# A change to a kernel

A Trainium2 kernel in raw Bass. Each change is traced through the code before it is run; then its result is given, and at the end why.

## The inputs

From the reference program:

~~~python
kernel_name = 'mk_seq_postln_d1_jaxref_r8_3d4cdb'
~~~

The reference program's inputs, by name, type and shape:

~~~text
L0_attn_hidden_states: float32 [4, 256, 512]
L0_attn_qkv_w: float32 [12288, 512]
L0_attn_out_w: float32 [512, 4096]
L0_attn_gate_w: float32 [4096, 512]
L0_attn_norm_w: float32 [4096]
L0_ffn_base_W: float32 [512, 512]
L0_ffn_base_b: float32 [512]
L0_ffn_router_W: float32 [15, 512]
L0_ffn_router_b: float32 [15]
L0_ffn_A: float32 [8, 16, 512]
L0_ffn_B: float32 [8, 512, 16]
L0_ffn_expert_map: int32 [15]
~~~

## The kernel

This version passes the check below. Parts that the changes do not touch are left out, as marked.

~~~python
import numpy as np
import concourse.bass as bass
from concourse import mybir
from concourse.alu_op_type import AluOpType as ALU
from contextlib import ExitStack
FP32 = mybir.dt.float32
FP32R = mybir.dt.float32r
I32 = mybir.dt.int32
ACT = mybir.ActivationFunctionType
AX = mybir.AxisListType
P = 128
BATCH, SEQ, HID = 4, 256, 512
TOK = BATCH * SEQ
TT = TOK // P
HEADS, BLOCK = 32, 32
KT = HID // P
HG = 4
GROUPS = HEADS // HG
W = 512
SC = SEQ + P
# ... lines 21 to 49 stand in the diff
            return ctx.enter_context(nc.sbuf_tensor(name, shape, dt))
        def sem(name):
            return ctx.enter_context(nc.semaphore(name))
        raw = sb("raw", [P, RAW, W])
        wh = sb("wh", [P, AHEAD, W], FP32R)
        wl = sb("wl", [P, AHEAD, W], FP32R)
        xh = sb("xh", [P, KT, TOK], FP32R)
        xl = sb("xl", [P, KT, TOK], FP32R)
        qh = sb("qh", [P, TOK], FP32R)
        ql = sb("ql", [P, TOK], FP32R)
        kh = sb("kh", [P, TOK], FP32R)
        kl = sb("kl", [P, TOK], FP32R)
# ... lines 62 to 65 left out
        yh = sb("yh", [P, HG, TOK], FP32R)
        yl = sb("yl", [P, HG, TOK], FP32R)
        sig = sb("sig", [P, 2, W])
        gate = sb("gate", [P, 2, W])
        sfull = sb("sfull", [P, 2, SC])
        sq = sb("sq", [P, 2, W])
        sqacc = sb("sqacc", [P, 2, W])
        acc = sb("acc", [P, TT, HID])
        dec = sb("dec", [P, 2, SC])
        nw = sb("nw", [P, HEADS])
        ident = sb("ident", [P, P])
        ones = sb("ones", [P, 2])
        rw = sb("rw", [P, KT, RANK])
        rh = sb("rh", [P, KT, RANK], FP32R)
        rl = sb("rl", [P, KT, RANK], FP32R)
# ... lines 81 to 101 stand in the diff
        ps = ctx.enter_context(nc.psum_tensor("ps", [P, 8, W], FP32))
        PROJ_B, S_B, AO_B = 0, 4, 6
        raw_in = [sem(f"raw_in{i}") for i in range(RAW)]
        dec_in = [sem(f"dec_in{i}") for i in range(2)]
        const_in = sem("const_in")
        stored = [sem(f"stored{t}") for t in range(TT)]
        split_hi, split_lo = sem("split_hi"), sem("split_lo")
        router_hi, router_lo = sem("router_hi"), sem("router_lo")
        proj_done, sig_done, silu_full = sem("proj_done"), sem("sig_done"), sem("silu_full")
        silu_hi, silu_lo, gate_done = sem("silu_hi"), sem("silu_lo"), sem("gate_done")
        s_done, s_full, s_hi, s_lo = sem("s_done"), sem("s_full"), sem("s_hi"), sem("s_lo")
# ... lines 113 to 119 stand in the diff
        ffn_done, ffn_read, out_ready = sem("ffn_done"), sem("ffn_read"), sem("out_ready")
        dve_step = sem("dve_step")
        block = ctx.enter_context(nc.Block())
        def half(i):
            return slice(i * W, i * W + W)
        def tile(t):
            return slice(t * P, t * P + P)
        def f32(ap):
# ... lines 128 to 145 stand in the diff
                    sp.wait_ge(split_lo, g * NCH + (m0 - RAW + 1))
                    src = stream[bass.ds(g * NCH + m0, 1), :, :].rearrange("a p n -> p (a n)")
                    sp.dma_start(raw[:, m0 % RAW, :], src).then_inc(raw_in[m0 % RAW], 16)
            for t in range(TT):
                m = NSTREAM + t
# ... lines 151 to 157 stand in the diff
                sp.dma_start(out[tile(t), :], acc[:, t, :]).then_inc(stored[t], 16)
            for t in range(TT):
                sp.wait_ge(stored[t], 16)
# ... lines 161 to 172 stand in the diff
                src = decay[bass.ds(h, 1), :, :].rearrange("a p n -> p (a n)")
# ... lines 174 to 183 stand in the diff
                    .then_inc(split_hi, 1)
            def front(g, i):
                n = silu_no(i)
                act.wait_ge(proj_done, g * NPROJ + (i + 1))
                if n >= 2 or not isinstance(g, int):
                    act.wait_ge(silu_lo, g * NSILU + (n - 1))
                nc.scalar.activation(sig[:, n % 2, :], ps[:, PROJ_B + i % 4, :], ACT.Sigmoid).then_inc(sig_done, 1)
            def back(g, i, dst):
                n = silu_no(i)
                act.wait_ge(silu_full, g * NSILU + (n + 1))
                nc.scalar.activation(dst, sig[:, n % 2, :], ACT.Copy).then_inc(silu_hi, 1)
            def gate_half(g, s, e):
                i = GJOB[s] + e
                act.wait_ge(proj_done, g * NPROJ + (i + 1))
# ... lines 198 to 205 stand in the diff
                r = (s - 1) % HG
                for e in range(2):
# ... lines 208 to 212 left out
                for e in range(2):
                    act.wait_ge(y_full, g * (2 * HG) + (2 * (s - 1) + e + 1))
                    nc.scalar.activation(yh[:, r, half(e)], gate[:, e, :], ACT.Copy).then_inc(y_hi, 1)
            def group(g, first):
                for s in range(HG):
                    q, k = QJOB[s], KJOB[s]
# ... lines 219 to 226 stand in the diff
                        for t in range(TT):
# ... lines 228 to 254 stand in the diff
            for m in range(XCH + AHEAD):
                arrived(act, 0, m)
                nc.scalar.activation(split_dst(m, xh, wh), raw[:, m % RAW, :], ACT.Copy)\
                    .then_inc(split_hi, 1)
            act.wait_ge(const_in, CONSTS * 16)
            nc.scalar.activation(rh[:, :, :], rw[:, :, :], ACT.Copy).then_inc(router_hi, 1)
            group(0, True)
# ... lines 262 to 285 stand in the diff
        def _(dve):
            def minus(dst, full, hi):
                return nc.vector.tensor_tensor(dst, full, f32(hi), ALU.subtract)
            def split_chunk(g, u):
                dve.wait_ge(split_hi, g * NCH + (XCH + AHEAD + u + 1))
                minus(wl[:, u % AHEAD, :], raw[:, (XCH + AHEAD + u) % RAW, :], wh[:, u % AHEAD, :])\
                    .then_inc(split_lo, 1)
            def front(g, i):
                n = silu_no(i)
                dve.wait_ge(sig_done, g * NSILU + (n + 1))
                nc.vector.tensor_tensor(sig[:, n % 2, :], ps[:, PROJ_B + i % 4, :], sig[:, n % 2, :], ALU.mult)\
                    .then_inc(silu_full, 1)
            def back(g, i, hi, lo):
                n = silu_no(i)
                dve.wait_ge(silu_hi, g * NSILU + (n + 1))
                minus(lo, sig[:, n % 2, :], hi).then_inc(silu_lo, 1)
            def mask(g, s, b):
                n = s * BATCH + b
                if n >= 2 or not isinstance(g, int):
                    dve.wait_ge(s_lo, g * (HG * BATCH) + (n - 1))
                dve.wait_ge(s_done, g * (HG * BATCH) + (n + 1))
                nc.vector.tensor_tensor(sfull[:, b % 2, :], ps[:, S_B + b % 2, 0:SC], dec[:, s % 2, :], ALU.mult)\
                    .then_inc(s_full, 1)
            def scores_lo(g, s, b):
                dve.wait_ge(s_hi, g * (HG * BATCH) + (s * BATCH + b + 1))
# ... lines 311 to 322 stand in the diff
                    a = 2 * (s - 1) + e
                    dve.wait_ge(sq_done, g * (2 * HG) + (a + 1))
                    dve.wait_ge(gate_done, g * NGATE + (a + 1))
                    h = g * HG + (s - 1)
                    scale = nw[:, h:h + 1] if isinstance(h, int) else nw[:, bass.ds(h, 1)]
# ... lines 328 to 337 left out
            def output(g, t):
                dve.wait_ge(o_done, g * TT + (t - TT + 1))
                dve.wait_ge(o_added, g * TT + (t + 1 - TT))
                nc.vector.tensor_tensor(acc[:, t, :], acc[:, t, :], ps[:, AO_B + t % 2, :], ALU.add)\
                    .then_inc(o_added, 1)
            def group(g, first):
                for s in range(HG):
                    q, k = QJOB[s], KJOB[s]
# ... lines 346 to 353 stand in the diff
                    if s > 0 or not first:
                        attention(g, s)
                    if s == 0:
                        for t in range(TT):
# ... lines 358 to 379 stand in the diff
            for m in range(XCH + AHEAD):
                dve.wait_ge(split_hi, m + 1)
                minus(split_dst(m, xl, wl), raw[:, m % RAW, :], split_dst(m, xh, wh)).then_inc(split_lo, 1)
# ... lines 383 to 389 left out
            steps = [0]
            def link(ins):
# ... lines 392 to 507 stand in the diff
                nc.tensor.matmul(dst, wt[0], mv_[0], start=start, stop=False)
                nc.tensor.matmul(dst, wt[0], mv_[1], start=False, stop=False)
                return nc.tensor.matmul(dst, wt[1], mv_[0], start=False, stop=stop)
            def chunk_ready(g, n):
                pe.wait_ge(split_lo, g * NCH + (XCH + n + 1))
            def bank_free(g, i):
                j, back = (i - 4, 0) if i >= 4 else (i - 4 + NPROJ, 1)
                if back and isinstance(g, int):
                    return
                if PROJ[j] == "g":
# ... lines 518 to 527 stand in the diff
            def both_halves(g, i, c):
                chunk_ready(g, c)
                project(g, i, c, 0)
                project(g, i + 1, c, 1)
            def values(g):
                for k in range(KT):
                    chunk_ready(g, VCH + k)
                for t in range(TT):
                    i = VJOB + t
                    bank_free(g, i)
                    for k in range(KT):
                        r = (VCH + k) % AHEAD
# ... lines 540 to 548 stand in the diff
                    q0 = b * SEQ
                    mm3(ps[:, S_B + b % 2, 0:SEQ], (kh[:, q0:q0 + P], kl[:, q0:q0 + P]),
                        (qh[:, q0:q0 + SEQ], ql[:, q0:q0 + SEQ]), True, True)
                    mm3(ps[:, S_B + b % 2, SEQ:SC], (kh[:, q0 + P:q0 + SEQ], kl[:, q0 + P:q0 + SEQ]),
                        (qh[:, q0 + P:q0 + SEQ], ql[:, q0 + P:q0 + SEQ]), True, True)\
                        .then_inc(s_done, 1)
# ... lines 555 to 560 stand in the diff
                        pe.wait_ge(y_full, g * (2 * HG) + (a - 1))
                    if s == 1 and not isinstance(g, int):
                        pe.wait_ge(o_added, g * TT + (TT - 1 + e))
                    for b in (2 * e, 2 * e + 1):
                        pe.wait_ge(s_lo, g * (HG * BATCH) + ((s - 1) * BATCH + b + 1))
                        o = (b % 2) * SEQ
                        mm3(ps[:, AO_B + e, o:o + SEQ], (vh[:, 2 * b, hs], vl[:, 2 * b, hs]),
                            (sh[:, b, 0:SEQ], sl[:, b, 0:SEQ]), True, False)
# ... lines 569 to 686 stand in the diff
    factor = f(1.0 - 1 / (32 - 1 + 1e-05) + 1e-05)
# ... lines 688 to 692 left out
def kernel(L0_attn_hidden_states, L0_attn_qkv_w, L0_attn_out_w, L0_attn_gate_w, L0_attn_norm_w, L0_ffn_base_W,
# ... lines 694 to 698 left out
    gate = np.asarray(L0_attn_gate_w).reshape(HEADS, P, KT, P)
# ... lines 700 to 704 left out
    xt = x.reshape(2, W, KT, P).transpose(0, 2, 3, 1).reshape(XCH, P, W)
    chunks = []
    for g in range(GROUPS):
        place = {"q": 0, "k": 0, "g": 0, "v": 0, "o": 0}
        for kind in CHUNKS:
# ... lines 710 to 717 left out
    chunks += list(wo[HEADS - HG:])
# ... lines 719 to 735 stand in the diff
    args = {n: nc.dram_tensor(n, a.shape, mybir.dt.from_np(a.dtype), kind="ExternalInput").ap()
            for n, a in arrays.items()}
    out = nc.dram_tensor("out", (TOK, HID), FP32, kind="ExternalOutput").ap()
    build(nc, out=out, **args)
    r = run_bass_kernel_spmd(nc, [arrays], core_ids=[0])
    return r.results[0]["out"].reshape(L0_attn_hidden_states.shape)
~~~

## The check

Each version is built for the chip and then run in the instruction-level simulator with its race detector on. The run must end, and the outputs must be finite and agree with the reference within bounds. A version can fail by a data race, a semaphore race, a deadlock, NaN or inf, wrong values, a read of memory that it has not written, or a refusal by the build. The simulator fills memory that was never written with NaN and refuses most reads of bytes that still belong to an earlier tile.

## Change 1, to the kernel above

~~~diff
--- before.py
+++ after.py
@@ -21,29 +21,30 @@
 NEXP, NROUTE, RANK = 8, 15, 16
 SCALING = 2.0
 EPS = 1e-5
-CHUNKS = (["q", "v", "v", "v", "v", "k", "g"] + ["q", "o", "o", "o", "o", "k", "g"]
+CHUNKS = (["q", "k", "v", "v", "v", "v", "g"] + ["q", "k", "o", "o", "o", "o", "g"]
           + ["q", "k", "g"] + ["q", "k", "g"])
 NCH = len(CHUNKS)
 QCH = [0, 7, 14, 17]
-KCH = [5, 12, 15, 18]
+KCH = [1, 8, 15, 18]
 GCH = [6, 13, 16, 19]
-VCH, OCH = 1, 8
+VCH, OCH = 2, 9
 AHEAD = 10
 RAW = 5
 XCH = 2 * KT
 TAIL_OCH, BASECH, ACH, BCH = 0, 4, 8, 9
 CONSTS = 8
 NSTREAM = XCH + GROUPS * NCH + AHEAD
-PROJ = ["q"] * 2 + ["v"] * TT + ["k"] * 2 + ["g"] * 2 + (["q"] * 2 + ["k"] * 2 + ["g"] * 2) * 3
+PROJ = ["q"] * 2 + ["k"] * 2 + ["v"] * TT + ["g"] * 2 + (["q"] * 2 + ["k"] * 2 + ["g"] * 2) * 3
 NPROJ = len(PROJ)
 NSILU = sum(j != "g" for j in PROJ)
 NGATE = NPROJ - NSILU
-QJOB, KJOB, GJOB, VJOB = [0, 14, 20, 26], [10, 16, 22, 28], [12, 18, 24, 30], 2
+QJOB, KJOB, GJOB, VJOB = [0, 14, 20, 26], [2, 16, 22, 28], [12, 18, 24, 30], 4
+TAIL_BANK = [4, 5, 0, 1, 2, 3, 6, 7]
 def silu_no(i):
     return sum(j != "g" for j in PROJ[:i])
 def gate_no(i):
     return sum(j == "g" for j in PROJ[:i])
-def build(nc, stream, x, decay, norm_w, base_b, router_w, router_b, expert_map, ident_in, ones_in, order_in, out):
+def build(nc, stream, x, decay, norm_w, base_b, router_w, router_b, expert_map, ident_in, ones_in, fresh_in, out):
     ctx = ExitStack()
     with ctx:
         def sb(name, shape, dt=FP32):
@@ -81,21 +82,23 @@
         bb = sb("bb", [P, HID])
         rb = sb("rb", [P, NROUTE])
         emap = sb("emap", [P, NROUTE], I32)
-        order = sb("order", [P, 2, NROUTE, NROUTE])
+        fresh = sb("fresh", [P, HG * NROUTE])
         route = sb("route", [P, NEXP, NROUTE])
         rms = sb("rms", [P, TT])
-        stat = sb("stat", [P, TT, 6])
-        mv = sb("mv", [P, TT, 2])
-        rstd = sb("rstd", [P, TT])
-        rs_v = sb("rs_v", [P, TT])
-        rs_t = sb("rs_t", [P, TT])
+        meansq = sb("meansq", [P, TT])
+        half_power = sb("half_power", [P, TT])
+        stat = sb("stat", [P, 2 * TT, 6])
+        mv = sb("mv", [P, 2 * TT, 2])
+        var_eps = sb("var_eps", [P, 2 * TT])
+        neg_mean = sb("neg_mean", [P, 2 * TT])
+        rstd = sb("rstd", [P, 2 * TT])
+        shift = sb("shift", [P, 2 * TT])
         prob = sb("prob", [P, HG, NROUTE])
         red = sb("red", [P, HG])
-        def as_cmp(buf):
-            flat = buf[:, :, :].rearrange("p a n -> p (a n)")[:, 0:HG * NROUTE * NROUTE]
-            return flat.rearrange("p (t i j) -> p t i j", t=HG, i=NROUTE)
-        cmp_a, cmp_b = as_cmp(sig), as_cmp(gate)
-        rank = sb("rank", [P, HG, NROUTE])
+        top = sb("top", [P, HG, NEXP])
+        above = sb("above", [P, HG, NROUTE])
+        equal = sb("equal", [P, HG, NROUTE])
+        taken = sb("taken", [P, HG, NROUTE])
         wexp = sb("wexp", [P, HG, NEXP, NROUTE])
         wsum = sb("wsum", [P, HG, NEXP])
         hw = sb("hw", [P, HG, P])
@@ -113,7 +116,10 @@
         att_done, sq_done, sq_added = sem("att_done"), sem("sq_done"), sem("sq_added")
         y_full, y_hi, y_lo = sem("y_full"), sem("y_hi"), sem("y_lo")
         o_done, o_added = sem("o_done"), sem("o_added")
-        ss_done, x1_done, ln1_done, bias_added = sem("ss_done"), sem("x1_done"), sem("ln1_done"), sem("bias_added")
+        ss_done, meansq_done, rms_done, power_set = sem("ss_done"), sem("meansq_done"), sem("rms_done"), sem("power_set")
+        acc_scaled, x_added, x1_done, stats_done = sem("acc_scaled"), sem("x_added"), sem("x1_done"), sem("stats_done")
+        affine_done, ln1_done, bias_added = sem("affine_done"), sem("ln1_done"), sem("bias_added")
+        pool_step = sem("pool_step")
         tr_done, tr_hi, tr_lo = sem("tr_done"), sem("tr_hi"), sem("tr_lo")
         hl_done, shifted, exp_done, hw_done = sem("hl_done"), sem("shifted"), sem("exp_done"), sem("hw_done")
         ht_done, ht_hi, ht_lo = sem("ht_done"), sem("ht_hi"), sem("ht_lo")
@@ -128,18 +134,20 @@
             return ap.bitcast(FP32)
         @block.sync
         def _(sp):
-            def load(m, slot, pos):
-                sp.dma_start(raw[:, slot, :], stream[m]).then_inc(raw_in[slot], 16)
-            for m in range(RAW):
-                load(m, m, m)
+            def load(m):
+                sp.dma_start(raw[:, m % RAW, :], stream[m]).then_inc(raw_in[m % RAW], 16)
+            for m in range(XCH + 1):
+                if m >= RAW:
+                    sp.wait_ge(split_lo, m - RAW + 1)
+                load(m)
             for dst, src in ((nw[:, :], norm_w), (ident[:, :], ident_in), (ones[:, :], ones_in),
                              (bb[:, :], base_b.partition_broadcast(P)), (rb[:, :], router_b.partition_broadcast(P)),
                              (emap[:, :], expert_map.partition_broadcast(P)), (rw[:, :, :], router_w),
-                             (order[:, :, :, :], order_in.partition_broadcast(P))):
+                             (fresh[:, :], fresh_in.partition_broadcast(P))):
                 sp.dma_start(dst, src).then_inc(const_in, 16)
-            for m in range(RAW, XCH + AHEAD):
+            for m in range(XCH + 1, XCH + AHEAD):
                 sp.wait_ge(split_lo, m - RAW + 1)
-                sp.dma_start(raw[:, m % RAW, :], stream[m]).then_inc(raw_in[m % RAW], 16)
+                load(m)
             with sp.Fori(0, GROUPS) as g:
                 for j in range(NCH):
                     m0 = XCH + AHEAD + j
@@ -151,7 +159,7 @@
                 if t < RAW:
                     sp.wait_ge(split_lo, m - RAW + 1)
                 else:
-                    sp.wait_ge(x1_done, t - RAW + 1)
+                    sp.wait_ge(x_added, t - RAW + 1)
                 sp.dma_start(raw[:, m % RAW, :], x[tile(t), :]).then_inc(raw_in[m % RAW], 16)
             for t in range(TT):
                 sp.wait_ge(out_ready, t + 1)
@@ -161,12 +169,11 @@
         def arrived(eng, g, m0):
             eng.wait_ge(raw_in[m0 % RAW], g * (16 * NCH // RAW) + 16 * (m0 // RAW + 1))
         def split_dst(m, xs, ws):
-            if m == KT:
+            if m == 0:
                 return ws[:, 0, :]
             if m > XCH:
                 return ws[:, m - XCH, :]
-            c = m if m < KT else m - 1
-            return xs[:, c % KT, half(c // KT)]
+            return xs[:, (m - 1) % KT, half((m - 1) // KT)]
         @block.scalar
         def _(act):
             def load_decay(h, slot):
@@ -174,10 +181,10 @@
                 act.dma_start(dec[:, slot, :], src).then_inc(dec_in[slot], 16)
             def split_chunk(g, u):
                 arrived(act, g, XCH + AHEAD + u)
-                kind, s = CHUNKS[u], sum(c == "k" for c in CHUNKS[:u])
-                if kind != "o":
-                    last = {"q": lambda: QJOB[s] + 2, "v": lambda: VJOB + TT, "k": lambda: KJOB[s] + 2, "g": lambda: GJOB[s - 1] + 2}[kind]()
-                    act.wait_ge(proj_done, g * NPROJ + last)
+                s = CHUNKS[:u].count("g")
+                if CHUNKS[u] != "o":
+                    jobs = {"q": QJOB[s] + 2, "k": KJOB[s] + 2, "v": VJOB + TT, "g": GJOB[s] + 2}[CHUNKS[u]]
+                    act.wait_ge(proj_done, g * NPROJ + jobs)
                 elif not isinstance(g, int):
                     act.wait_ge(o_done, g * TT)
                 nc.scalar.activation(wh[:, u % AHEAD, :], raw[:, (XCH + AHEAD + u) % RAW, :], ACT.Copy)\
@@ -198,8 +205,8 @@
                 if s > 0 or not isinstance(g, int):
                     act.wait_ge(y_lo, g * (2 * HG) + (2 * (s - 1) + e + 1))
                 nc.scalar.activation(gate[:, e, :], ps[:, PROJ_B + i % 4, :], ACT.Sigmoid).then_inc(gate_done, 1)
-            def scores(g, s):
-                for b in range(BATCH):
+            def scores(g, s, batches):
+                for b in batches:
                     act.wait_ge(s_full, g * (HG * BATCH) + (s * BATCH + b + 1))
                     nc.scalar.activation(sh[:, b, :], sfull[:, b % 2, :], ACT.Copy).then_inc(s_hi, 1)
             def attention(g, s):
@@ -219,8 +226,13 @@
                     front(g, q)
                     front(g, q + 1)
                     back(g, q, qh[:, half(0)])
+                    front(g, k)
+                    back(g, q + 1, qh[:, half(1)])
+                    front(g, k + 1)
+                    back(g, k, kh[:, half(0)])
+                    back(g, k + 1, kh[:, half(1)])
                     split_chunk(g, QCH[s])
-                    back(g, q + 1, qh[:, half(1)])
+                    split_chunk(g, KCH[s])
                     if s > 0 or not first:
                         attention(g, s)
                     if s == 0:
@@ -228,27 +240,14 @@
                             front(g, VJOB + t)
                             if t:
                                 back(g, VJOB + t - 1, vh[:, t - 1, :])
-                        front(g, k)
                         back(g, VJOB + TT - 1, vh[:, TT - 1, :])
-                    else:
-                        front(g, k)
-                    c = {0: VCH, 1: OCH}.get(s)
-                    if c is not None:
-                        split_chunk(g, c)
-                    front(g, k + 1)
-                    back(g, k, kh[:, half(0)])
-                    back(g, k + 1, kh[:, half(1)])
-                    if c is not None:
-                        split_chunk(g, c + 1)
                     gate_half(g, s, 0)
-                    if c is not None:
-                        split_chunk(g, c + 2)
+                    scores(g, s, (0, 1))
                     gate_half(g, s, 1)
-                    if c is not None:
-                        split_chunk(g, c + 3)
-                    scores(g, s)
+                    scores(g, s, (2, 3))
                     load_decay(g * HG + (s + 2), s % 2)
-                    split_chunk(g, KCH[s])
+                    for u in {0: range(VCH, VCH + KT), 1: range(OCH, OCH + HG)}.get(s, ()):
+                        split_chunk(g, u)
                     split_chunk(g, GCH[s])
             load_decay(0, 0)
             load_decay(1, 1)
@@ -262,24 +261,48 @@
             with act.Fori(1, GROUPS) as g:
                 group(g, False)
             attention(GROUPS, 0)
+            def scale_acc(t):
+                nc.scalar.activation(acc[:, t, :], acc[:, t, :], ACT.Copy, scale=rms[:, t:t + 1]).then_inc(acc_scaled, 1)
+            def normalize(n, done):
+                act.wait_ge(affine_done, n + 1)
+                nc.scalar.activation(acc[:, n % TT, :], acc[:, n % TT, :], ACT.Identity, scale=rstd[:, n:n + 1],
+                                     bias=shift[:, n:n + 1]).then_inc(done, 1)
             def transposed(t):
                 act.wait_ge(tr_done, t + 1)
-                nc.scalar.activation(xh[:, :, tile(t)], ps[:, AO_B + t % 2, :].rearrange("p (k n) -> p k n", k=KT),
+                nc.scalar.activation(xh[:, :, tile(t)], ps[:, 4 + t % 2, :].rearrange("p (k n) -> p k n", k=KT),
                                      ACT.Copy).then_inc(tr_hi, 1)
             def exponent(f):
                 act.wait_ge(shifted, f + 1)
                 nc.scalar.activation(prob[:, :, :], prob[:, :, :], ACT.Exp).then_inc(exp_done, 1)
             def lora_transposed(f):
                 act.wait_ge(ht_done, f + 1)
-                nc.scalar.activation(qh[:, half(f)], ps[:, AO_B, :], ACT.Copy).then_inc(ht_hi, 1)
+                nc.scalar.activation(qh[:, half(f)], ps[:, 4, :], ACT.Copy).then_inc(ht_hi, 1)
+            act.wait_ge(rms_done, 1)
+            act.wait_ge(o_added, GROUPS * TT)
+            for t in range(TT):
+                scale_acc(t)
             for t in range(4):
-                transposed(t)
+                normalize(t, ln1_done)
+            transposed(0)
+            transposed(1)
+            normalize(4, ln1_done)
+            normalize(5, ln1_done)
+            transposed(2)
+            transposed(3)
+            normalize(6, ln1_done)
+            normalize(7, ln1_done)
+            transposed(4)
+            transposed(5)
             exponent(0)
-            for t in range(4, TT):
-                transposed(t)
+            transposed(6)
+            transposed(7)
             lora_transposed(0)
             exponent(1)
+            for t in range(4):
+                normalize(TT + t, out_ready)
             lora_transposed(1)
+            for t in range(4, TT):
+                normalize(TT + t, out_ready)
             for i in range(2):
                 act.wait_ge(dec_in[i], 16 * (HEADS // 2 + 1))
         @block.vector
@@ -311,12 +334,11 @@
                 minus(sl[:, b, :], sfull[:, b % 2, :], sh[:, b, :]).then_inc(s_lo, 1)
             def scores(g, s):
                 dve.wait_ge(dec_in[s % 2], g * (16 * HG // 2) + 16 * (s // 2 + 1))
-                mask(g, s, 0)
-                mask(g, s, 1)
-                for b in range(BATCH):
+                for b in (0, 2):
+                    mask(g, s, b)
+                    mask(g, s, b + 1)
                     scores_lo(g, s, b)
-                    if b + 2 < BATCH:
-                        mask(g, s, b + 2)
+                    scores_lo(g, s, b + 1)
             def attention(g, s):
                 r = (s - 1) % HG
                 for e in range(2):
@@ -346,8 +368,13 @@
                     front(g, q)
                     front(g, q + 1)
                     back(g, q, qh[:, half(0)], ql[:, half(0)])
+                    front(g, k)
+                    back(g, q + 1, qh[:, half(1)], ql[:, half(1)])
+                    front(g, k + 1)
+                    back(g, k, kh[:, half(0)], kl[:, half(0)])
+                    back(g, k + 1, kh[:, half(1)], kl[:, half(1)])
                     split_chunk(g, QCH[s])
-                    back(g, q + 1, qh[:, half(1)], ql[:, half(1)])
+                    split_chunk(g, KCH[s])
                     if s == 1 and not first:
                         for t in range(TT):
                             output(g, t)
@@ -358,22 +385,10 @@
                             front(g, VJOB + t)
                             if t:
                                 back(g, VJOB + t - 1, vh[:, t - 1, :], vl[:, t - 1, :])
-                        front(g, k)
                         back(g, VJOB + TT - 1, vh[:, TT - 1, :], vl[:, TT - 1, :])
-                    else:
-                        front(g, k)
-                    c = {0: VCH, 1: OCH}.get(s)
-                    if c is not None:
-                        split_chunk(g, c)
-                    front(g, k + 1)
-                    back(g, k, kh[:, half(0)], kl[:, half(0)])
-                    back(g, k + 1, kh[:, half(1)], kl[:, half(1)])
-                    if c is not None:
-                        split_chunk(g, c + 1)
-                        split_chunk(g, c + 2)
-                        split_chunk(g, c + 3)
                     scores(g, s)
-                    split_chunk(g, KCH[s])
+                    for u in {0: range(VCH, VCH + KT), 1: range(OCH, OCH + HG)}.get(s, ()):
+                        split_chunk(g, u)
                     split_chunk(g, GCH[s])
             nc.vector.memset(sqacc[:, :, :], 0.0).then_inc(sq_added, 2)
             nc.vector.memset(acc[:, :, :], 0.0).then_inc(o_added, TT)
@@ -392,116 +407,128 @@
                 steps[0] += 1
                 ins.then_inc(dve_step, 1)
                 dve.wait_ge(dve_step, steps[0])
-            def rsqrt(dst, v):
-                link(nc.vector.tensor_scalar(dst.bitcast(I32), v.bitcast(I32), -0.5, float(0x5f3759df),
-                                             ALU.mult, ALU.add))
-                t = rs_t[:, 0:v.shape[1]]
-                for _ in range(4):
-                    link(nc.vector.tensor_tensor(t, dst, dst, ALU.mult))
-                    link(nc.vector.scalar_tensor_tensor(out=t, in0=t, scalar=-0.5, in1=v, op0=ALU.mult, op1=ALU.mult))
-                    link(nc.vector.scalar_tensor_tensor(out=dst, in0=t, scalar=1.5, in1=dst, op0=ALU.add,
-                                                        op1=ALU.mult))
-            def moments(t):
-                link(nc.vector.bn_stats(stat[:, t, :], acc[:, t, :]))
-                link(nc.vector.bn_aggr(mv[:, t, :], stat[:, t, :]))
-            def inverse_deviation(t0, n):
-                link(nc.vector.tensor_scalar(rs_v[:, t0:t0 + n], mv[:, t0:t0 + n, 1], EPS, None, ALU.add))
-                rsqrt(rstd[:, t0:t0 + n], rs_v[:, t0:t0 + n])
-            def normalize(t):
-                return nc.vector.tensor_scalar(acc[:, t, :], acc[:, t, :], mv[:, t, 0:1], rstd[:, t:t + 1],
-                                               ALU.subtract, ALU.mult)
+            def moments(n):
+                link(nc.vector.bn_stats(stat[:, n, :], acc[:, n % TT, :]))
+                nc.vector.bn_aggr(mv[:, n, :], stat[:, n, :]).then_inc(stats_done, 1)
             def first_residual(t):
-                m = NSTREAM + t
-                output(GROUPS, t)
-                dve.wait_ge(o_added, GROUPS * TT + t + 1)
-                arrived(dve, 0, m)
-                ins = nc.vector.scalar_tensor_tensor(out=acc[:, t, :], in0=acc[:, t, :], scalar=rms[:, t:t + 1],
-                                                     in1=raw[:, m % RAW, :], op0=ALU.mult, op1=ALU.add)
-                ins.then_inc(x1_done, 1)
+                dve.wait_ge(o_done, (GROUPS - 1) * TT + t + 1)
+                dve.wait_ge(x_added, t + 1)
+                nc.vector.scalar_tensor_tensor(out=acc[:, t, :], in0=ps[:, TAIL_BANK[t], :], scalar=rms[:, t:t + 1],
+                                               in1=acc[:, t, :], op0=ALU.mult, op1=ALU.add).then_inc(x1_done, 1)
                 dve.wait_ge(x1_done, t + 1)
                 moments(t)
             def transposed(t):
                 dve.wait_ge(tr_hi, t + 1)
-                minus(xl[:, :, tile(t)], ps[:, AO_B + t % 2, :].rearrange("p (k n) -> p k n", k=KT),
+                minus(xl[:, :, tile(t)], ps[:, 4 + t % 2, :].rearrange("p (k n) -> p k n", k=KT),
                       xh[:, :, tile(t)]).then_inc(tr_lo, 1)
             def router(f):
                 dve.wait_ge(hl_done, f + 1)
-                lg = ps[:, S_B, :].rearrange("p (t n) -> p t n", t=4)[:, :, 0:NROUTE]
-                link(nc.vector.tensor_tensor(prob[:, :, :], lg, rb[:, :].unsqueeze(1).broadcast_to([P, 4, NROUTE]), ALU.add))
+                each = [P, HG, NROUTE]
+                lg = ps[:, 6, :].rearrange("p (t n) -> p t n", t=HG)[:, :, 0:NROUTE]
+                link(nc.vector.tensor_tensor(prob[:, :, :], lg, rb[:, :].unsqueeze(1).broadcast_to(each), ALU.add))
                 link(nc.vector.tensor_reduce(red[:, :], prob[:, :, :], AX.X, ALU.max))
-                nc.vector.tensor_tensor(prob[:, :, :], prob[:, :, :], red[:, :].unsqueeze(2).broadcast_to([P, 4, NROUTE]),
+                nc.vector.tensor_tensor(prob[:, :, :], prob[:, :, :], red[:, :].unsqueeze(2).broadcast_to(each),
                                         ALU.subtract).then_inc(shifted, 1)
                 dve.wait_ge(exp_done, f + 1)
                 link(nc.vector.tensor_reduce(red[:, :], prob[:, :, :], AX.X, ALU.add))
                 link(nc.vector.reciprocal(red[:, :], red[:, :]))
-                link(nc.vector.tensor_tensor(prob[:, :, :], prob[:, :, :], red[:, :].unsqueeze(2).broadcast_to([P, 4, NROUTE]),
-                                             ALU.mult))
-                pj = prob[:, :, :].unsqueeze(2).broadcast_to([P, 4, NROUTE, NROUTE])
-                pi = prob[:, :, :].unsqueeze(3).broadcast_to([P, 4, NROUTE, NROUTE])
-                later = order[:, 0:1, :, :].broadcast_to([P, 4, NROUTE, NROUTE])
-                earlier = order[:, 1:2, :, :].broadcast_to([P, 4, NROUTE, NROUTE])
-                link(nc.vector.tensor_tensor(cmp_a[:, :, :, :], pj, pi, ALU.is_gt))
-                link(nc.vector.tensor_tensor(cmp_b[:, :, :, :], pj, pi, ALU.is_ge))
-                link(nc.vector.tensor_tensor(cmp_a[:, :, :, :], cmp_a[:, :, :, :], later, ALU.mult))
-                link(nc.vector.tensor_tensor(cmp_b[:, :, :, :], cmp_b[:, :, :, :], earlier, ALU.mult))
-                link(nc.vector.tensor_tensor(cmp_a[:, :, :, :], cmp_a[:, :, :, :], cmp_b[:, :, :, :], ALU.add))
-                link(nc.vector.tensor_reduce(rank[:, :, :], cmp_a[:, :, :, :], AX.X, ALU.add))
-                link(nc.vector.scalar_tensor_tensor(out=prob[:, :, :], in0=rank[:, :, :], scalar=float(NEXP),
-                                                    in1=prob[:, :, :], op0=ALU.is_lt, op1=ALU.mult))
-                link(nc.vector.tensor_tensor(wexp[:, :, :, :], prob[:, :, :].unsqueeze(2).broadcast_to([P, 4, NEXP, NROUTE]),
-                                             route[:, :, :].unsqueeze(1).broadcast_to([P, 4, NEXP, NROUTE]), ALU.mult))
+                link(nc.vector.tensor_tensor(prob[:, :, :], prob[:, :, :],
+                                             red[:, :].unsqueeze(2).broadcast_to(each), ALU.mult))
+                for q in range(HG):
+                    link(nc.vector.max(top[:, q, :], prob[:, q, :]))
+                eighth = top[:, :, NEXP - 1:NEXP].broadcast_to(each)
+                link(nc.vector.tensor_tensor(above[:, :, :], prob[:, :, :], eighth, ALU.is_gt))
+                link(nc.vector.tensor_tensor(equal[:, :, :], prob[:, :, :], eighth, ALU.is_equal))
+                link(nc.vector.tensor_reduce(red[:, :], above[:, :, :], AX.X, ALU.add))
+                link(nc.vector.tensor_tensor_scan(taken[:, :, :].rearrange("p t n -> p (t n)"), fresh[:, :],
+                                                  equal[:, :, :].rearrange("p t n -> p (t n)"), 0.0,
+                                                  ALU.mult, ALU.add))
+                link(nc.vector.tensor_tensor(taken[:, :, :], taken[:, :, :],
+                                             red[:, :].unsqueeze(2).broadcast_to(each), ALU.add))
+                link(nc.vector.scalar_tensor_tensor(out=equal[:, :, :], in0=taken[:, :, :], scalar=float(NEXP),
+                                                    in1=equal[:, :, :], op0=ALU.is_le, op1=ALU.mult))
+                link(nc.vector.tensor_tensor(above[:, :, :], above[:, :, :], equal[:, :, :], ALU.add))
+                link(nc.vector.tensor_tensor(prob[:, :, :], prob[:, :, :], above[:, :, :], ALU.mult))
+                link(nc.vector.tensor_tensor(wexp[:, :, :, :],
+                                             prob[:, :, :].unsqueeze(2).broadcast_to([P, HG, NEXP, NROUTE]),
+                                             route[:, :, :].unsqueeze(1).broadcast_to([P, HG, NEXP, NROUTE]), ALU.mult))
                 link(nc.vector.tensor_reduce(wsum[:, :, :], wexp[:, :, :, :], AX.X, ALU.add))
                 nc.vector.tensor_tensor(hw[:, :, :].rearrange("p t (e r) -> p t e r", e=NEXP),
-                                        ps[:, S_B + 1, :].rearrange("p (t e r) -> p t e r", t=4, e=NEXP),
-                                        wsum[:, :, :].unsqueeze(3).broadcast_to([P, 4, NEXP, RANK]), ALU.mult).then_inc(hw_done, 1)
+                                        ps[:, 7, :].rearrange("p (t e r) -> p t e r", t=HG, e=NEXP),
+                                        wsum[:, :, :].unsqueeze(3).broadcast_to([P, HG, NEXP, RANK]),
+                                        ALU.mult).then_inc(hw_done, 1)
             def lora_transposed(f):
                 dve.wait_ge(ht_hi, f + 1)
-                minus(ql[:, half(f)], ps[:, AO_B, :], qh[:, half(f)]).then_inc(ht_lo, 1)
+                minus(ql[:, half(f)], ps[:, 4, :], qh[:, half(f)]).then_inc(ht_lo, 1)
             def second_residual(t):
                 dve.wait_ge(ffn_done, t + 1)
                 dve.wait_ge(bias_added, t + 1)
-                nc.vector.tensor_tensor(acc[:, t, :], acc[:, t, :], ps[:, PROJ_B + t % 4, :], ALU.add)\
-                    .then_inc(ffn_read, 1)
+                nc.vector.tensor_tensor(acc[:, t, :], acc[:, t, :], ps[:, t % 4, :], ALU.add).then_inc(ffn_read, 1)
                 dve.wait_ge(ffn_read, t + 1)
-                moments(t)
+                moments(TT + t)
             for e in range(NEXP):
                 link(nc.vector.tensor_scalar(route[:, e, :], emap[:, :], float(e), SCALING, ALU.is_equal, ALU.mult))
             dve.wait_ge(ss_done, 1)
-            link(nc.vector.tensor_scalar(rs_v[:, :], ps[:, S_B, 0:TT], 1.0 / (HEADS * P), EPS, ALU.mult, ALU.add))
-            rsqrt(rms[:, :], rs_v[:, :])
+            nc.vector.tensor_scalar(meansq[:, :], ps[:, 7, 0:TT], 1.0 / (HEADS * P), EPS, ALU.mult, ALU.add)\
+                .then_inc(meansq_done, 1)
             for t in range(4):
                 first_residual(t)
-            inverse_deviation(0, 4)
-            for t in range(4):
-                normalize(t).then_inc(ln1_done, 1)
+            transposed(0)
+            transposed(1)
             first_residual(4)
             first_residual(5)
-            for t in range(4):
-                transposed(t)
+            transposed(2)
+            transposed(3)
             first_residual(6)
             first_residual(7)
-            inverse_deviation(4, 4)
-            for t in range(4, TT):
-                normalize(t).then_inc(ln1_done, 1)
+            transposed(4)
+            transposed(5)
             router(0)
-            for t in range(4, TT):
-                transposed(t)
+            transposed(6)
+            transposed(7)
             lora_transposed(0)
             router(1)
-            for f in range(2):
-                for t in range(4 * f, 4 * f + 4):
-                    second_residual(t)
-                inverse_deviation(4 * f, 4)
-                for t in range(4 * f, 4 * f + 4):
-                    normalize(t).then_inc(out_ready, 1)
-                if f == 0:
-                    lora_transposed(1)
+            for t in range(4):
+                second_residual(t)
+            lora_transposed(1)
+            for t in range(4, TT):
+                second_residual(t)
         @block.gpsimd
         def _(pool):
-            pool.wait_ge(const_in, CONSTS * 16)
-            for t in range(TT):
+            steps = [0]
+            def link(ins):
+                steps[0] += 1
+                ins.then_inc(pool_step, 1)
+                pool.wait_ge(pool_step, steps[0])
+            def affine(n):
+                pool.wait_ge(stats_done, n + 1)
+                nc.gpsimd.tensor_scalar(neg_mean[:, n:n + 1], mv[:, n, 0:1], -1.0, None, ALU.mult)
+                link(nc.gpsimd.tensor_scalar(var_eps[:, n:n + 1], mv[:, n, 1:2], EPS, None, ALU.add))
+                link(nc.gpsimd.tensor_tensor(rstd[:, n:n + 1], var_eps[:, n:n + 1], half_power[:, 0:1], ALU.pow))
+                nc.gpsimd.tensor_tensor(shift[:, n:n + 1], neg_mean[:, n:n + 1], rstd[:, n:n + 1], ALU.mult)\
+                    .then_inc(affine_done, 1)
+            def add_x(t):
+                m = NSTREAM + t
+                pool.wait_ge(acc_scaled, t + 1)
+                arrived(pool, 0, m)
+                nc.gpsimd.tensor_tensor(acc[:, t, :], acc[:, t, :], raw[:, m % RAW, :], ALU.add).then_inc(x_added, 1)
+            def add_bias(t):
                 pool.wait_ge(tr_done, t + 1)
                 nc.gpsimd.tensor_tensor(acc[:, t, :], acc[:, t, :], bb[:, :], ALU.add).then_inc(bias_added, 1)
+            link(nc.gpsimd.memset(half_power[:, :], -0.5))
+            pool.wait_ge(const_in, CONSTS * 16)
+            pool.wait_ge(meansq_done, 1)
+            nc.gpsimd.tensor_tensor(rms[:, :], meansq[:, :], half_power[:, :], ALU.pow).then_inc(rms_done, 1)
+            add_x(0)
+            add_x(1)
+            for t in range(TT):
+                if t + 2 < TT:
+                    add_x(t + 2)
+                affine(t)
+            for t in range(TT):
+                add_bias(t)
+            for t in range(TT):
+                affine(TT + t)
         @block.tensor
         def _(pe):
             def mm3(dst, wt, mv_, start, stop):
@@ -518,10 +545,12 @@
                     pe.wait_ge(gate_done, g * NGATE + (gate_no(j) + 1 - back * NGATE))
                 else:
                     pe.wait_ge(silu_full, g * NSILU + (silu_no(j) + 1 - back * NSILU))
-            def project(g, i, c, e):
+            def project(g, i, c, e, ready=None):
                 bank_free(g, i)
                 r = c % AHEAD
                 for k in range(KT):
+                    if ready is not None:
+                        ready(k)
                     last = mm3(ps[:, PROJ_B + i % 4, :], (wh[:, r, tile(k)], wl[:, r, tile(k)]),
                                (xh[:, k, half(e)], xl[:, k, half(e)]), k == 0, k == KT - 1)
                 last.then_inc(proj_done, 1)
@@ -540,9 +569,9 @@
                         last = mm3(ps[:, PROJ_B + i % 4, :], (xh[:, k, tile(t)], xl[:, k, tile(t)]),
                                    (wh[:, r, :], wl[:, r, :]), k == 0, k == KT - 1)
                     last.then_inc(proj_done, 1)
-            def scores(g, s):
+            def scores(g, s, batches):
                 pe.wait_ge(silu_lo, g * NSILU + (silu_no(KJOB[s] + 1) + 1))
-                for b in range(BATCH):
+                for b in batches:
                     n = s * BATCH + b
                     if n >= 2 or not isinstance(g, int):
                         pe.wait_ge(s_full, g * (HG * BATCH) + (n - 1))
@@ -555,6 +584,8 @@
             def attention(g, s):
                 r = (s - 1) % HG
                 hs = slice(r * P, r * P + P)
+                if s == 1:
+                    pe.wait_ge(silu_lo, g * NSILU + (silu_no(VJOB + TT - 1) + 1))
                 for e in range(2):
                     a = 2 * (s - 1) + e
                     if a >= 2 or not isinstance(g, int) or g > 0:
@@ -569,118 +600,143 @@
                         last = mm3(ps[:, AO_B + e, o + P:o + SEQ], (vh[:, 2 * b + 1, hs], vl[:, 2 * b + 1, hs]),
                                    (sh[:, b, SEQ:SC], sl[:, b, SEQ:SC]), False, True)
                     last.then_inc(att_done, 1)
-            def output(g, t, ch0):
+            def output(g, t):
                 if t < 2:
                     pe.wait_ge(y_lo, g * (2 * HG))
-                elif not (isinstance(g, int) and t >= 6):
+                else:
                     pe.wait_ge(o_added, g * TT + (t - 1))
                 for hh in range(HG):
-                    r = (ch0 + hh) % AHEAD
+                    r = (OCH + hh) % AHEAD
                     last = mm3(ps[:, AO_B + t % 2, :], (yh[:, hh, tile(t)], yl[:, hh, tile(t)]),
                                (wh[:, r, :], wl[:, r, :]), hh == 0, hh == HG - 1)
                 last.then_inc(o_done, 1)
             def group(g, first):
                 for s in range(HG):
                     if s == 0 and first:
-                        pe.wait_ge(split_lo, KT + 1)
-                        project(g, 0, 0, 0)
+                        project(g, 0, 0, 0, ready=lambda k: pe.wait_ge(split_lo, k + 2))
                         pe.wait_ge(split_lo, XCH + 1)
                         project(g, 1, 0, 1)
                     else:
                         both_halves(g, QJOB[s], QCH[s])
+                    both_halves(g, KJOB[s], KCH[s])
                     if s == 1 and not first:
                         chunk_ready(g, OCH + HG - 1)
                         for t in range(TT):
-                            output(g, t, OCH)
+                            output(g, t)
                     if s > 0 or not first:
                         attention(g, s)
                     if s == 0:
                         values(g)
-                    both_halves(g, KJOB[s], KCH[s])
-                    both_halves(g, GJOB[s], GCH[s])
-                    scores(g, s)
+                    chunk_ready(g, GCH[s])
+                    project(g, GJOB[s], GCH[s], 0)
+                    scores(g, s, (0, 1))
+                    project(g, GJOB[s] + 1, GCH[s], 1)
+                    scores(g, s, (2, 3))
             group(0, True)
             with pe.Fori(1, GROUPS) as g:
                 group(g, False)
+            def tail_output(t, heads):
+                for hh in heads:
+                    last = mm3(ps[:, TAIL_BANK[t], :], (yh[:, hh, tile(t)], yl[:, hh, tile(t)]),
+                               (wh[:, TAIL_OCH + hh, :], wl[:, TAIL_OCH + hh, :]), hh == 0, hh == HG - 1)
+                return last
             def sum_of_squares():
                 pe.wait_ge(sq_added, 2 + 2 * HEADS)
+                pe.wait_ge(y_full, 2 * HEADS)
                 for t in range(TT):
-                    last = nc.tensor.matmul(ps[:, S_B, t:t + 1], sqacc[:, t // 4, tile(t % 4)], ones[:, 0:1],
+                    last = nc.tensor.matmul(ps[:, 7, t:t + 1], sqacc[:, t // 4, tile(t % 4)], ones[:, 0:1],
                                             start=True, stop=True)
                 last.then_inc(ss_done, 1)
             def transposed(t):
                 pe.wait_ge(ln1_done, t + 1)
-                if t in (0, 1):
-                    pe.wait_ge(o_added, GROUPS * TT + 5 + t)
-                elif t in (4, 5):
-                    pe.wait_ge(o_added, GROUPS * TT + 3 + t)
-                else:
+                if t >= 2:
                     pe.wait_ge(tr_lo, t - 1)
                 for k in range(KT):
-                    last = nc.tensor.transpose(ps[:, AO_B + t % 2, tile(k)], acc[:, t, tile(k)], ident[:, :])
+                    last = nc.tensor.transpose(ps[:, 4 + t % 2, tile(k)], acc[:, t, tile(k)], ident[:, :])
                 last.then_inc(tr_done, 1)
             def router_and_lora(f):
                 if f:
                     pe.wait_ge(hw_done, f)
+                else:
+                    pe.wait_ge(x1_done, TT)
                 for t in range(4 * f, 4 * f + 4):
                     pe.wait_ge(tr_lo, t + 1)
                     q = t % 4
                     for k in range(KT):
-                        xt = (xh[:, k, tile(t)], xl[:, k, tile(t)])
-                        mm3(ps[:, S_B, q * P:q * P + RANK], xt, (rh[:, k, :], rl[:, k, :]), k == 0, k == KT - 1)
+                        mm3(ps[:, 6, q * P:q * P + RANK], (xh[:, k, tile(t)], xl[:, k, tile(t)]),
+                            (rh[:, k, :], rl[:, k, :]), k == 0, k == KT - 1)
                     for k in range(KT):
-                        xt = (xh[:, k, tile(t)], xl[:, k, tile(t)])
-                        last = mm3(ps[:, S_B + 1, tile(q)], xt, (wh[:, ACH, tile(k)], wl[:, ACH, tile(k)]),
-                                   k == 0, k == KT - 1)
+                        last = mm3(ps[:, 7, tile(q)], (xh[:, k, tile(t)], xl[:, k, tile(t)]),
+                                   (wh[:, ACH, tile(k)], wl[:, ACH, tile(k)]), k == 0, k == KT - 1)
                 last.then_inc(hl_done, 1)
             def base(t):
-                if t >= 4:
+                pe.wait_ge(tr_lo, t + 1)
+                if t < 4:
+                    pe.wait_ge(x1_done, t + 3)
+                else:
                     pe.wait_ge(ffn_read, t - 3)
                 for k in range(KT):
-                    mm3(ps[:, PROJ_B + t % 4, :], (xh[:, k, tile(t)], xl[:, k, tile(t)]),
+                    mm3(ps[:, t % 4, :], (xh[:, k, tile(t)], xl[:, k, tile(t)]),
                         (wh[:, BASECH + k, :], wl[:, BASECH + k, :]), k == 0, False)
             def lora(t):
-                mm3(ps[:, PROJ_B + t % 4, :], (qh[:, tile(t)], ql[:, tile(t)]), (wh[:, BCH, :], wl[:, BCH, :]),
+                mm3(ps[:, t % 4, :], (qh[:, tile(t)], ql[:, tile(t)]), (wh[:, BCH, :], wl[:, BCH, :]),
                     False, True).then_inc(ffn_done, 1)
             def lora_transposed(f):
                 pe.wait_ge(hw_done, f + 1)
+                pe.wait_ge(tr_lo, TT - 1)
                 if f:
                     pe.wait_ge(ht_lo, f)
-                else:
-                    pe.wait_ge(tr_lo, TT - 1)
                 for q in range(4):
-                    last = nc.tensor.transpose(ps[:, AO_B, tile(q)], hw[:, q, :], ident[:, :])
+                    last = nc.tensor.transpose(ps[:, 4, tile(q)], hw[:, q, :], ident[:, :])
                 last.then_inc(ht_done, 1)
+            pe.wait_ge(y_lo, 2 * (HEADS - 1))
+            chunk_ready(GROUPS, TAIL_OCH + HG - 1)
+            pe.wait_ge(gate_done, GROUPS * NGATE)
+            first_heads = range(HG - 1)
+            tail_output(2, first_heads)
+            tail_output(3, first_heads)
             attention(GROUPS, 0)
-            chunk_ready(GROUPS, TAIL_OCH + HG - 1)
-            output(GROUPS, 0, TAIL_OCH)
-            output(GROUPS, 1, TAIL_OCH)
+            tail_output(4, first_heads)
+            tail_output(5, first_heads)
             sum_of_squares()
-            for t in range(2, 6):
-                output(GROUPS, t, TAIL_OCH)
-            for t in range(4):
-                transposed(t)
+            tail_output(0, first_heads)
+            tail_output(1, first_heads)
+            pe.wait_ge(y_lo, 2 * HEADS)
+            for t in range(6):
+                tail_output(t, [HG - 1]).then_inc(o_done, 1)
+            pe.wait_ge(meansq_done, 1)
             for t in (6, 7):
-                pe.wait_ge(tr_lo, t - 3)
-                output(GROUPS, t, TAIL_OCH)
+                tail_output(t, range(HG)).then_inc(o_done, 1)
             pe.wait_ge(router_lo, 1)
             chunk_ready(GROUPS, BCH)
+            transposed(0)
+            transposed(1)
+            base(0)
+            transposed(2)
+            transposed(3)
+            base(1)
+            transposed(4)
+            transposed(5)
             router_and_lora(0)
-            for t in range(4):
-                base(t)
-            for t in range(4, TT):
-                transposed(t)
+            base(2)
+            transposed(6)
+            transposed(7)
+            base(3)
+            lora_transposed(0)
             router_and_lora(1)
-            lora_transposed(0)
             pe.wait_ge(ht_lo, 1)
             for t in range(4):
                 lora(t)
-            for t in range(4, TT):
-                base(t)
+            base(4)
+            base(5)
             lora_transposed(1)
+            base(6)
             pe.wait_ge(ht_lo, 2)
-            for t in range(4, TT):
-                lora(t)
+            lora(4)
+            lora(5)
+            lora(6)
+            base(7)
+            lora(7)
 def decay_tables():
     f = np.float32
     base = f(1.0 / 2.0 ** (8.0 / HEADS))
@@ -719,17 +775,17 @@
     chunks += list(np.asarray(L0_ffn_base_W).reshape(HID, KT, P).transpose(1, 2, 0))
     chunks.append(np.asarray(L0_ffn_A).reshape(NEXP * RANK, KT, P).transpose(2, 1, 0).reshape(P, W))
     chunks.append(np.asarray(L0_ffn_B).transpose(0, 2, 1).reshape(NEXP * RANK, HID))
-    stream = np.stack(list(xt[:KT]) + chunks[:1] + list(xt[KT:]) + chunks[1:])
+    stream = np.stack(chunks[:1] + list(xt) + chunks[1:])
     router = np.zeros((P, KT, RANK), np.float32)
     router[:, :, :NROUTE] = np.asarray(L0_ffn_router_W).reshape(NROUTE, KT, P).transpose(2, 1, 0)
-    i = np.arange(NROUTE)
-    order = np.stack([i[None, :] > i[:, None], i[None, :] < i[:, None]]).astype(np.float32)
+    fresh = np.ones((HG, NROUTE), np.float32)
+    fresh[:, 0] = 0.0
     arrays = {
         "stream": stream, "x": x, "decay": decay_tables(),
         "norm_w": np.asarray(L0_attn_norm_w).reshape(HEADS, P).T,
         "base_b": np.asarray(L0_ffn_base_b), "router_w": router, "router_b": np.asarray(L0_ffn_router_b),
         "expert_map": np.asarray(L0_ffn_expert_map),
-        "ident_in": np.eye(P, dtype=np.float32), "ones_in": np.ones((P, 2), np.float32), "order_in": order,
+        "ident_in": np.eye(P, dtype=np.float32), "ones_in": np.ones((P, 2), np.float32), "fresh_in": fresh.reshape(-1),
     }
     arrays = {n: np.ascontiguousarray(a) for n, a in arrays.items()}
     nc = bacc.Bacc("TRN2", target_bir_lowering=False, num_devices=1, dynamic_dma_scratch_size=1024)
~~~

### Trace

1. Hunks in order.
- Constants: CHUNKS, KCH, VCH, OCH, PROJ, KJOB, VJOB reordered (k before v/o); TAIL_BANK added.
- Buffers: `order`, `rank`, `rs_*`, `cmp_*` go; `fresh`, `meansq`, `half_power`, `var_eps`, `neg_mean`, `shift`, `top`, `above`, `equal`, `taken` come; `stat`, `mv`, `rstd` double.
- Semaphores: `meansq_done`, `rms_done`, `acc_scaled`, `x_added`, `stats_done`, `affine_done`, `pool_step` and the unused `power_set`.
- SP: chunk 0 first, constants after m=8; tail x loads wait on `x_added`.
- ACT: split order, q then k, scores in pairs, `scale_acc`, `normalize`.
- DVE: same order; new router selection; rsqrt removed.
- Pool: pow, x add, bias add, affine.
- PE: reordered groups, `tail_output`, banks 0..7, tail interleave.
- Host: stream order, `fresh` table.

2. Constants. CHUNKS is q k v v v v g / q k o o o o g / q k g / q k g: 20 entries, k at 1, 8, 15, 18, g at 6, 13, 16, 19, v at 2, o at 9. PROJ is 2+2+8+2+18=32; KJOB 2, 16, 22, 28 and VJOB 4 match. NSILU is 24 and NGATE 8.

3. Startup. m=0 goes to wh slot 0, m=1..8 to xh[(m-1)%4, half((m-1)//4)], m=9..17 to slots 1..9. Host `chunks[:1] + list(xt) + chunks[1:]` agrees. For project(0,0), k=0 waits `split_lo` 2, meaning m=0,1 are done; k=3 waits 5, so m=4 is done. Half 1 waits 9. Could the later constant loads stall? Loads up to m=8 wait only on splits, which need raw alone; ACT asks for `const_in` after its 18 splits. Eight constant DMAs still make CONSTS * 16.

4. Split order on ACT and DVE: 0,1,2-5,6 | 7,8,9-12,13 | 14,15,16 | 17,18,19, strictly ascending on both engines. u writes slot u%10, which chunk u held, after `proj_done` of its jobs (k at u=8: 18; g at u=6: 14; v: 12). The o chunks wait `o_done` g*8, reached by `output(g, t)` at s=1. In group 0 there is no o wait; can ACT's u=10 overwrite slot 0 while DVE's u=0 split reads it? u=10 is m=28, loaded only after `split_lo` 24, past m=18. PE needs: chunk 12 at s=1 comes from u=2 in s=0; chunk 9 of the next group from u=19; all are behind in program order. No cycle.

5. q/k pipelining. ACT runs front0, front1, back0, front2, back1, front3, back2, back3; DVE the same. front2 waits `silu_lo` 1, given by DVE back0, which needs only ACT back0. front3 waits `silu_lo` 2, from DVE back1 after DVE front2, which needs `sig_done` 3, already issued. Is kh overwritten early? front(k) waits `proj_done`, and that matmul follows scores(s-1) on PE; the Trainium skill's TensorE page says matmuls complete in program order. Closed.

6. vh readiness moved: scores at s=0 now waits `silu_lo` 4 only, which does not cover v. The new `pe.wait_ge(silu_lo, g * NSILU + (silu_no(VJOB + TT - 1) + 1))` gives 12 at s==1, before vh is read. Later s and the next group's s=0 follow it. vh's overwrite at s=0 follows PE attention(g,0) through `proj_done`.

7. Bank reuse. Job 2 waits job 30 (g): g*8 + 6+1-8 = 8g-1; job 3 waits 8g. Job 16 waits gate 1, job 12 waits silu job 8. These are the right previous users of i%4. Scores in pairs: mask n waits `s_lo` n-1; DVE does masks 0,1, lows 0,1, masks 2,3. PE batch 2 waits `s_full` of batch 0. ACT scores (0,1) precede gate half 1, and PE's project for that half needs only `silu_full`/`gate_done` of an older job. No cycle. `load_decay` follows `s_full` of batch 3, so dec is free.

8. Tail PE. `y_lo` 62 covers heads up to 30, so yh rows 0..2 are ready. t=2,3 use banks 0,1, last k jobs, consumed before scores(7,3) by its `silu_lo` wait; t=4,5 use 2,3, covered by `gate_done` 64. t=0,1 use 4,5: attention(8,0) waits all 128 `s_lo`, hence all masks. Sum of squares in bank 7 waits `sq_added` 66 and `y_full` 64. t=7 refills bank 7 after `meansq_done`. Head 3 arrives with start False after `y_lo` 64, so each bank's group was opened once by head 0. `o_done` rises 57..64 in t order.

9. acc chain. ACT waits `rms_done` and `o_added` 64 (8+7*8), scales t; Pool waits `acc_scaled` t+1 and raw, adds x; DVE waits `x_added` and `o_done` 56+t+1. Result: rms*(acc+tail)+x, as before. Raw: m=178 is slot 3, load 36, and `arrived` asks 16*36. x load t=5 waits `x_added` 1, its slot's earlier reader.

10. Is Pool `affine` ordered? `neg_mean` is written without a link, then `var_eps` linked. The GPSIMD page warns about reads of partitions another core wrote; here each core reads its own partitions, and each Q7 is strict FIFO, so by completion of the later `var_eps` on all cores `neg_mean` is finished. `rstd` is linked before `shift`. `half_power` is linked after memset. All operands are SBUF. ALU.pow in a Pool `tensor_tensor`: the Trainium skill does not say whether it is accepted; this stays a residual risk. Scale as a [P,1] pointer on ACT is a described form; its Copy case is a smaller residual risk.

11. Could the tail stall? ACT normalize 3 needs affine 3, after add_x(5), with raw free by `x_added` 1. DVE fr0-3 precede transposed(0). ACT normalize 4 needs DVE fr4, after DVE transposed(1), after ACT transposed(1): in order. normalize 6 needs fr6 after transposed(3). exponent(0) needs PE router(0), requiring `x1_done` 8 and `tr_lo` 4. transposed(6) needs `tr_lo` 5, which DVE gives before router(0). normalize 8..11 need second_residual 0..3, needing `ffn_done` 4, issued before PE lora_transposed(1). No cycle.

12. Tail bank reuse. base(0) bank 0 held t=2: `x1_done` 3; base(3) bank 3 held t=5: 6. Router banks 6,7 held t=6,7: `x1_done` 8. transposed(0) bank 4 held t=0: `ln1_done` 1 follows its residual. lora_transposed(0) waits `tr_lo` 7, transposed(6)'s last read of bank 4; the second waits `ht_lo` 1. base(4) waits `ffn_read` 1. hw rewrite in router(1) follows `ht_hi` 1. add_bias waits `tr_done`, the last PE read of acc[t].

13. Router values. Top eight from 15 per token; `above` counts strictly greater; scan is fresh*state+equal with fresh 0 at each row's start, giving an inclusive tie count. Kept when count plus above is at most 8, lowest index first, as the old rank did. `shift` = -mean*rstd, so normalization matches. Every DVE step is linked.

14. Space: order frees 1800 bytes and additions sum to fewer, so the total falls.

15. No fault is found. The riskiest new access is the tail's early use of banks 0..5, closed by `pe.wait_ge(gate_done, GROUPS * NGATE)` with the `silu_lo` wait in scores and the `s_lo` waits in attention. The remaining doubt is the build's acceptance of pow on Pool. The forecast is a pass.

Verdict before the run: it passes the check (chance of passing: 85 in 100).

### Result

The version passed the check.

## Why change 1 passed

A near version deadlocked:

~~~text
DeadlockException: Deadlock detected!
simulate(): machine quiescent with 37 timeline(s) still parked — deadlock:
  core 0 I-1124: parked on SemWait { wait: SyncWait { sync_type: semaphore, id: 146, ant_name: Some("affine_done"), wait_mode: sem_ge_imm, wait_value: Some(1), wait_reg: None }, receive_overhead_ns: 8 }
  core 0 I-2010: parked on SemWait { wait: SyncWait { sync_type: semaphore, id: 136, ant_name: Some("o_done"), wait_mode: sem_ge_imm, wait_value: Some(65), wait_reg: None }, receive_overhead_ns: 11 }
[cut]
~~~

From that version to this one:

~~~diff
--- before.py
+++ after.py
@@ -412,5 +412,5 @@
                 nc.vector.bn_aggr(mv[:, n, :], stat[:, n, :]).then_inc(stats_done, 1)
             def first_residual(t):
-                dve.wait_ge(o_done, GROUPS * TT + t + 1)
+                dve.wait_ge(o_done, (GROUPS - 1) * TT + t + 1)
                 dve.wait_ge(x_added, t + 1)
                 nc.vector.scalar_tensor_tensor(out=acc[:, t, :], in0=ps[:, TAIL_BANK[t], :], scalar=rms[:, t:t + 1],
~~~

The easiest place to break was the count at which the tail residual takes the PE's last output sums. Before the tail the PE raises `o_done` only in the group's `output(g, t)`, which group 0 skips, so groups 1 to 7 give 7*8 = 56. The tail adds eight more through `tail_output(t, [HG - 1]).then_inc(o_done, 1)` for t = 0..5 and `tail_output(t, range(HG)).then_inc(o_done, 1)` for 6 and 7: 57 to 64. The passing line `dve.wait_ge(o_done, (GROUPS - 1) * TT + t + 1)` asks 57 for t = 0 and 64 for t = 7, exactly the increment of that tile.

The near version asked `GROUPS * TT + t + 1`, 65 for t = 0, while the total is 64. The message shows I-2010 parked on `o_done` 65, which fits `first_residual(0)` on the Vector engine. Without it no `moments(0)` runs, `stats_done` stays 0 and Pool's `affine(0)` cannot finish. I-1124, parked on `affine_done` 1, is therefore likely the Scalar engine's `normalize(0, ln1_done)`.

The deciding rule comes from the code's increments and the message: a wait above the semaphore's final total is never met. The bank side holds as well: `gate_done` 64, `s_lo` 128 and `y_full` 64 precede the tail's use of banks 2-3, 4-5 and 6-7.

The trace in hindsight. Steps 8 and 9 decided it: "`o_done` rises 57..64 in t order" against a residual wait of 56+t+1, the very count the near version missed. One statement is false. Step 13 says "Every DVE step is linked": in `router` the subtraction increments `shifted` and the final multiply increments `hw_done`, both outside `link`; the first is ordered by the `exp_done` wait. Step 8's reading of `y_lo`, `y_full` and `sq_added` rests partly on left-out lines that raise them. The result settles step 10's doubts: the build accepts `ALU.pow` on Pool and the Copy activation with a pointer scale, and the simulator's values agree. It settles nothing about a chip, where this version is not run.

To carry over. When a tail loop replaces calls that raised a running semaphore, recount the total from every issuing loop, including the group that skips it, and compare each wait of the tail with that total.
